# A change to a kernel

A Trainium2 kernel in raw Bass. Each change is traced through the code before it is run; then its result is given, and at the end why.

## The inputs

The reference program's inputs, by name, type and shape:

~~~text
x: float32 [2500, 256]
src: int32 [80000]
dst: int32 [80000]
L0_gnn_W: float32 [4, 256, 64]
L0_gnn_a_src: float32 [4, 64]
L0_gnn_a_dst: float32 [4, 64]
L0_ffn_router_w: float32 [8, 256]
L0_ffn_w1: float32 [8, 256, 256]
L0_ffn_b1: float32 [8, 256]
L0_ffn_w2: float32 [8, 256, 256]
L0_ffn_b2: float32 [8, 256]
L1_gnn_Wq: float32 [256, 256]
L1_gnn_bq: float32 [256]
L1_gnn_Wk: float32 [256, 256]
L1_gnn_bk: float32 [256]
L1_gnn_Wv: float32 [256, 256]
L1_gnn_bv: float32 [256]
L1_gnn_Wo: float32 [256, 256]
L1_gnn_bo: float32 [256]
L1_gnn_W1: float32 [256, 512]
L1_gnn_b1: float32 [512]
L1_gnn_W2: float32 [512, 256]
L1_gnn_b2: float32 [256]
L1_gnn_bn1_g: float32 [256]
L1_gnn_bn1_b: float32 [256]
L1_gnn_bn2_g: float32 [256]
L1_gnn_bn2_b: float32 [256]
L1_ffn_Wr: float32 [256, 8]
L1_ffn_br: float32 [8]
L1_ffn_W1: float32 [8, 256, 512]
L1_ffn_b1: float32 [8, 512]
L1_ffn_W2: float32 [8, 512, 256]
L1_ffn_b2: float32 [8, 256]
L1_ffn_gamma: float32 [256]
L1_ffn_beta: float32 [256]
~~~

## The kernel

This version passes the check below. Parts that the changes do not touch are left out, as marked.

~~~python
from contextlib import ExitStack, contextmanager
import numpy as np
import concourse.bass as bass
from concourse import mybir
F32 = mybir.dt.float32
BF16 = mybir.dt.bfloat16
I32 = mybir.dt.int32
I16 = mybir.dt.int16
U32 = mybir.dt.uint32
F32R = mybir.dt.float32r
ALU = mybir.AluOpType
ACT = mybir.ActivationFunctionType
AX = mybir.AxisListType
ENG = mybir.EngineType
P = 128
# ... lines 16 to 18 left out
NT = -(-N // P)
NP = NT * P
# ... lines 21 to 24 left out
E = 80000
# ... lines 26 to 30 left out
GT = 4
GE = GT * P
NG = -(-E // GE)
# ... lines 34 to 36 left out
GC = len(GROUPS)
GP = GROUPS[0]
# ... lines 39 to 66 left out
class Phase:
    used = []
    def __init__(self, nc, ctx, tag):
        self.nc, self.ctx, self.tag = nc, ctx, tag
    def sb(self, name, shape, dt=F32, side="left"):
        return self.ctx.enter_context(self.nc.sbuf_tensor(f"{self.tag}_{name}", shape, dt, side=side))
    def ps(self, name, shape, dt=F32):
        return self.ctx.enter_context(self.nc.psum_tensor(f"{self.tag}_{name}", shape, dt))
    def sem(self, name):
        sem = self.ctx.enter_context(self.nc.semaphore(f"{self.tag}_{name}"))
        self.used.append(sem)
        return sem
# ... lines 79 to 85 left out
        self.eng, self.sem, self.count = eng, sem, 0
# ... lines 87 to 113 left out
def front(nc, s, io, w, loads, esed, parts, H):
# ... lines 115 to 119 left out
    with ExitStack() as ctx:
# ... lines 121 to 128 left out
        less, one = m.sb("less", [GP, GC, NP], BF16), m.sb("one", [GP, 1], BF16)
# ... lines 130 to 132 left out
        before, passed, entered = m.sb("before", [NT - 1, NG - 1]), m.sb("passed", [NT - 1, NS]), m.sb("entered", [NT - 1, FULL])
# ... lines 134 to 141 left out
        mean, gap, var, std, rstd, shift = (m.sb(n, [P, NT]) for n in ("mean", "gap", "var", "std", "rstd", "shift"))
# ... lines 143 to 159 left out
        with nc.Block() as block:
            @block.gpsimd
            def _(pool):
                exact = dict(allow_small_or_imprecise_dtypes=True)
                pool.memset(s.ident[:, :], 0.0).then_inc(ident_zero, 1)
                pool.memset(one[:, :], 1.0).then_inc(row_set, 1)
# ... lines 166 to 178 left out
                pool.iota(s.lane_row[:, :], [[1, P]], base=0, channel_multiplier=0, **exact).then_inc(consts_set, 1)
                pool.iota(s.tile_base[:, :], [[P, NT]], base=0, channel_multiplier=0, **exact).then_inc(consts_set, 1)
                pool.memset(ones[:, :], 1.0).then_inc(consts_set, 1)
                pool.wait_ge(groups_ready, 1)
                for a in range(NT):
                    pool.indirect_dma_start(out=s.near[:, a, :], out_offset=None, in_=io["dst"].rearrange("(g e) -> g e", e=NEAR),
                                            in_offset=bass.IndirectOffsetOnAxis(ap=s.group_int[:, a:a + 1], axis=0)).then_inc(s.near_gathered, 16)
# ... lines 186 to 191 left out
            def _(sp):
# ... lines 193 to 206 left out
                sp.dma_start(end_int[:, :], io["dst"][0:(NG - 1) * GE].rearrange("(a g e) -> a g e", a=1, e=GE)[:, :, GE - 1], **slow).then_inc(ends_in, 16)
# ... lines 208 to 217 left out
            def _(act):
# ... lines 219 to 231 left out
                def normalized(tiles):
                    for a in tiles:
                        act.activation(s.xn[:, a, :], s.x[:, a, :], ACT.Identity, scale=rstd[:, a:a + 1], bias=shift[:, a:a + 1]).then_inc(xn_early, 1)
# ... lines 235 to 377 left out
            def _(pe):
# ... lines 379 to 404 left out
                for a in range(NT):
                    for c, groups in enumerate(GROUPS):
                        mm = pe.matmul(ps_count[:, a:a + 1], less[0:groups, c, a * P:(a + 1) * P], one[0:groups, :], start=c == 0, stop=c == GC - 1)
# ... lines 408 to 434 left out
def normalize(nc, s, w, tag, loads=(), finish=None, retired=()):
    BANKS = 6
    PARTS = slice(0, 3 * SUB), slice(3 * SUB, NT)
    with ExitStack() as ctx:
        m = Phase(nc, ctx, tag)
        stats = m.sb("stats", [P, NT, 6])
        mean, gap, var, std, rstd, shift = (m.sb(n, [P, NT]) for n in ("mean", "gap", "var", "std", "rstd", "shift"))
# ... lines 442 to 446 left out
        with nc.Block() as block:
# ... lines 448 to 455 left out
            def _(pool):
                for sem in retired:
                    pool.sem_clear(sem)
            @block.vector
            def _(dve):
# ... lines 461 to 466 left out
                def variance(tiles):
# ... lines 468 to 470 left out
                    link(dve.tensor_tensor(gap[:, tiles], stats[:, tiles, 1], stats[:, tiles, 4], ALU.subtract))
                    link(dve.tensor_tensor(gap[:, tiles], gap[:, tiles], gap[:, tiles], ALU.mult))
                    link(dve.tensor_scalar(gap[:, tiles], gap[:, tiles], 0.25, LN_EPS, ALU.mult, ALU.add))
                    link(dve.tensor_tensor(var[:, tiles], stats[:, tiles, 2], stats[:, tiles, 5], ALU.add))
                    link(dve.scalar_tensor_tensor(out=var[:, tiles], in0=var[:, tiles], scalar=1.0 / D, in1=gap[:, tiles], op0=ALU.mult, op1=ALU.add))
# ... lines 476 to 479 left out
                statistics(slice(late.start, late.start + 2))
# ... lines 481 to 484 left out
                statistics(slice(late.start + 2, late.stop))
# ... lines 486 to 490 left out
                for i in range(NB * KB):
                    dve.wait_ge(copied, i + 1)
                    cols = slice((i // KB) * TB, (i // KB + 1) * TB)
                    low_part(dve, w.xt[1][:, i % KB, cols], ps_t[i % BANKS][:, :], w.xt[0][:, i % KB, cols]).then_inc(lows_ready, 1)
            @block.scalar
            def _(act):
# ... lines 497 to 501 left out
                for a in range(PARTS[0].stop):
                    act.activation(s.xn[:, a, :], s.x[:, a, :], ACT.Identity, scale=rstd[:, a:a + 1], bias=shift[:, a:a + 1]).then_inc(xn_ready[0], 1)
# ... lines 504 to 533 left out
def place_score(pool, line, first_edge, node, a, scattered):
    pool.indirect_dma_start(out=line[:, :], out_offset=bass.IndirectOffsetOnAxis(ap=first_edge[:, a:a + 1], axis=0),
                            in_=node[:, a, :], in_offset=None).then_inc(scattered, 16)
def edge_scores(nc, s, block, between, stage, tag, edge, parts, node, node_dram, line, dst_line, dst_start, H, placed):
# ... lines 538 to 542 left out
    with ExitStack() as ctx:
        m = Phase(nc, ctx, tag)
# ... lines 545 to 556 left out
        band_set, gap_set, moved, keys_ready = (m.sem(n) for n in ("band_set", "gap_set", "moved", "keys_ready"))
# ... lines 558 to 563 left out
        def _(pool):
            def place_scores():
# ... lines 566 to 574 left out
                pool.indirect_dma_start(out=dst_start[:, :], out_offset=None, in_=node_dram[:, :],
                                        in_offset=bass.IndirectOffsetOnAxis(ap=s.chunk_dst[:, :], axis=0)).then_inc(scattered, 16)
            each, late = (22, 8) if H == 4 else (14, 10)
            def looked_up(turn, j):
                if isinstance(turn, int) and (turn, j) == (0, 2 * QUAD * GT):
                    pool.wait_ge(moved, 1)
                    return True
                items = j * each // (STAGES * QUAD * GT)
                more = j == 0 or items > (j - 1) * each // (STAGES * QUAD * GT)
# ... lines 584 to 590 left out
        def _(act):
            def load(two, b, first):
                if not first:
                    act.wait_ge(pair_in, two * 16)
                act.dma_start(pair[0:2, b, :, :].rearrange("p i e -> p (i e)"),
                              s.src_pair[:, bass.ds(two * (2 * ITEM * P), 2 * ITEM * P)]).then_inc(pair_in, 16)
# ... lines 597 to 630 left out
        def _(dve):
# ... lines 632 to 636 left out
            def select(it, q, sub):
                dve.wait_ge(looked, it * SUBS + (sub + 1))
                found = ps_e[(q * SUBS + sub) % BANKS][:, :].rearrange("p (t c) -> p t c", c=SLOT)[:, :, 0:C].rearrange("p t (g h) -> p t h g", h=H)
                dve.tensor_reduce(edge[:, bass.ds(it * ITEM + sub * SL, SL), :], found, AX.X, ALU.max).then_inc(picked, 1)
# ... lines 641 to 647 left out
            dve.tensor_scalar(which[:, :], s.lane_row[:, :], LOW - 0.5, s.node_of[:, 0:1], ALU.is_ge, ALU.is_equal).then_inc(which_set, 1)
# ... lines 649 to 651 left out
            own = s.ident[:, LOW:KEYS].unsqueeze(2).broadcast_to([P, HI, H])
            dve.tensor_scalar(keys[:, 0, :, :], own, 1.0, BIG, ALU.subtract, ALU.mult).then_inc(gap_set, 1)
            dve.memset(keys[:, 1:3, :, :], 0.0).then_inc(gap_set, 1)
            dve.wait_ge(gap_set, 2)
            dve.wait_ge(moved, 1)
            for first in range(0, HI, BANK_HI):
                his = slice(first, min(first + BANK_HI, HI))
# ... lines 659 to 672 left out
        def _(pe):
# ... lines 674 to 680 left out
            def look_up(it, q, first):
                pe.wait_ge(hot_ready, it + 1)
                for sub in range(SUBS):
# ... lines 684 to 686 left out
                    for t in range(SL):
                        cols = slice((sub * SL + t) * P, (sub * SL + t + 1) * P)
# ... lines 689 to 709 left out
            with pe.Fori(1, NITEM // lanes - 1) as turn:
                with pe.Fori(0, 2) as two:
                    b = pair[:, bass.ds(two, 1), :, :].rearrange("p a i e -> p (a i) e")
# ... lines 713 to 718 left out
LENT = slice(NT // 2, NT)
STEPS_BOUND = "the staircase's steps stay within these bounds"
def steps_through(nc, s, engine, quad):
    _, (steps,) = nc.values_load_multi_w_load_instructions(
        s.release[0:1, bass.ds(quad, 1)], engines=[engine])
# ... lines 724 to 736 left out
    def before(self, turn, slot, same_set=False):
# ... lines 738 to 742 left out
class Gathers:
    def __init__(self, s, m, tag, order):
        self.order = order
        self.index = m.sb("index", [P, 2, SETS * QUAD * GT], I32)
        self.row_in = s.row_in[tag]
        self.index_ready, self.quad_begun = m.sem("index_ready"), m.sem("quad_begun")
    def landed(self, pool, turn, slot):
        pool.wait_ge(self.row_in[slot % SETS], self.order.before(turn, slot, True) * (16 * QUAD * GT))
    def take_indices(self, pool, s, turn, half):
        pool.sem_inc(self.quad_begun, 1)
        columns = SETS * QUAD * GT
        pool.tensor_copy(self.index[:, half, :], s.src_col[:, bass.ds(turn * (2 * columns) + half * columns, columns)]).then_inc(self.index_ready, 1)
def gather_quad(pool, s, g, turn, slot, groups, free=None):
    tiles = groups * GT if groups == QUAD else LEFT_TILES
# ... lines 757 to 774 left out
    for i in range(tiles):
        if isinstance(turn, int) and (turn, slot) == LAST and i == GT:
            g.landed(pool, turn, OTHER)
        column = slot % SETS * (QUAD * GT) + i
        group_in = g.row_in[(OTHER if isinstance(turn, int) and (turn, slot) == LAST and i >= GT else slot) % SETS]
        pool.indirect_dma_start(out=g.ring[:, slot * QUAD + i // GT, i % GT, :], out_offset=None, in_=s.table[:, :],
                                in_offset=bass.IndirectOffsetOnAxis(ap=g.index[:, slot // SETS, column:column + 1], axis=0)).then_inc(group_in, 16)
class Stage:
    def __init__(self, s, m, tag, order):
        self.order, self.begun = order, 0
        self.index = m.sb("stage_index", [P, 2, STAGES, QUAD * GT], I32)
# ... lines 786 to 793 left out
def gather_ahead(pool, s, stage, place_scores=None, scores_taken=None, looked_up=None):
    tiles = QUAD * GT
    span = STAGES * stage.order.spacing * tiles
    def take_indices(i, half):
        first = stage.order.ahead_quad(i) - (stage.order.spacing - 1)
        columns = s.src_col[:, bass.ds(first * tiles, span)].rearrange("p (b k t) -> p b k t", b=STAGES, t=tiles)
        pool.tensor_copy(stage.index[:, half, :, :], columns[:, :, stage.order.spacing - 1, :]).then_inc(stage.index_ready, 1)
    def gather(i, b, half, first, turn=None):
# ... lines 802 to 804 left out
        for t in range(tiles):
            if turn is not None and looked_up(turn, b * tiles + t):
                pool.sem_inc(stage.quad_begun, 1)
            pool.indirect_dma_start(out=stage.rows[:, b, t, :], out_offset=None, in_=s.table[:, :],
                                    in_offset=bass.IndirectOffsetOnAxis(ap=stage.index[:, half, b, t:t + 1], axis=0)).then_inc(stage.staged[b], 16)
# ... lines 810 to 843 left out
def store_ahead(sp, s, stage, i, b):
    tiles = QUAD * GT
    sp.wait_ge(stage.staged[b], (i + (STAGES - b)) * (16 * tiles // STAGES))
    sp.dma_start(s.ahead[bass.ds(i, 1), :, 0:tiles * stage.rows.shape[3]].rearrange("a p f -> p (a f)"),
                 stage.rows[:, b, :, :].rearrange("p t f -> p (t f)")).then_inc(stage.stored[b], 16)
def edge_weights(nc, s, block, between, g, stage, picks, tag, edge, dst_line, dst_start, acc, best_weight, H, self_loops):
    GH = 4
    groups = H // GH
    with ExitStack() as ctx:
        m = Phase(nc, ctx, tag)
# ... lines 854 to 876 left out
        def _(pool):
            for q in range(RQ):
                if q == RQ - STAGES:
                    stage.all_stored(pool)
                sums = (lambda quad: pool.wait_ge(between.summed, steps_through(nc, s, ENG.Pool, quad - g.order.free))) if q >= g.order.free else None
# ... lines 882 to 927 left out
        def _(dve):
            link = Chain(dve, chain)
            link(dve.memset(carry_row[:, :, :], -BIG))
            for way, flag in enumerate((s.begin_flag, s.end_flag)):
                link(dve.tensor_reduce(pass_col[:, way:way + 1], flag[:, :], AX.X, ALU.min))
                link(dve.tensor_copy(pass_cols[:, way, :], pass_col[:, way:way + 1].broadcast_to([P, H])))
            flip = slice(None, None, -1)
# ... lines 935 to 943 left out
            def carries(way):
                dve.wait_ge(border_turned, way + 1)
                order = slice(None) if way == 0 else flip
# ... lines 947 to 983 left out
                    add_each(heads, lambda h: dve.scalar_tensor_tensor(out=line[:, h, :], in0=line[:, h, :], scalar=NEG, in1=line[:, h, :], op0=ALU.mult, op1=ALU.max))
                add_each(heads, lambda h: dve.tensor_tensor(src_line[:, h, :], src_line[:, h, :], full[:, h, :], ALU.subtract))
                dve.wait_ge(by_head, heads_done[0])
                dve.sem_inc(shifted, 1)
        return CT * len(backs)
def pass_messages(nc, s, block, between, g, stage, backs, tag, weight, most, acc, H, loads=()):
    O = D // H
# ... lines 991 to 996 stand in the diff
        m = Phase(nc, ctx, tag)
        ring, row_in, order = g.ring, g.row_in, g.order
        if most is None:
            pick = m.sb("pick", [P, DEPTH, GT, P])
        else:
            pick = s.xn[:, LENT, :].rearrange("p a d -> p (a d)")[:, 0:DEPTH * GT * P].rearrange("p (b t j) -> p b t j", b=DEPTH, t=GT)
        msg = m.sb("msg", [P, DEPTH, GT, W])
        ps_m = [m.ps(f"ps_m{i}", [P, 512]) for i in range(DEPTH)]
        ps_lane = m.ps("ps_lane", [P, 512])
        lane_row = ps_lane[:, 0:P]
        ps_w = [m.ps(f"ps_w{i}", [P, 512]) for i in range(COPIES)]
# ... lines 1008 to 1013 stand in the diff
            with eng.Fori(1, order.turns + 1) as turn:
                for slot in range(RQ):
                    each(turn, slot, QUAD)
            for turn in range(order.turns + 1, FULL // RQ):
                for slot in range(RQ):
                    each(turn, slot, QUAD)
            for slot in range(FULL % RQ):
# ... lines 1021 to 1023 left out
        def step_values(engine, n, cols, tops, waited):
            _, values = nc.values_load_multi_w_load_instructions(
                s.steps[0:1, bass.ds(n, 1), cols], engines=[engine])
            return [nc.s_assert_within(v, 0, top) if held else nc.s_assert_within(v, 0, top, skip_runtime_bounds_check_because=STEPS_BOUND)
                    for v, top, held in zip(values, tops, waited)]
# ... lines 1029 to 1041 left out
        def _(pool):
            def lead(turn, slot):
                if not isinstance(turn, int):
                    return FAR
                return max(NEARBY, FAR - (turn - (order.turns + 1)) * RQ - slot // 2)
            def gather(turn, slot, groups):
                if not order.is_ahead(turn, slot):
                    gather_quad(pool, s, g, turn, slot, groups, lambda quad: pool.wait_ge(summed, steps_through(nc, s, ENG.Pool, quad - lead(turn, slot))))
            quads(pool, gather)
        @block.sync
# ... lines 1052 to 1057 stand in the diff
            lead = min(3, order.spacing - 1)
            def report(turn, slot, groups):
                if slot + lead < RQ and order.is_ahead(turn, slot + lead):
                    i, first = order.ahead_index(turn, slot + lead), (slot + lead) * QUAD
                    sp.wait_ge(msg_ready, steps_through(nc, s, ENG.SP, turn * RQ + (slot + lead) - RQ))
                    sp.dma_start(ring[:, first:first + QUAD, :, :].rearrange("p a t f -> p (a t f)"),
                                 s.ahead[bass.ds(i, 1), :, 0:QUAD * GT * (D + H)].rearrange("a p f -> p (a f)")).then_inc(ahead_in, 16)
                if order.is_ahead(turn, slot):
                    sp.wait_ge(ahead_in, (order.ahead_index(turn, slot) + 1) * 16)
                elif isinstance(turn, int) and (turn, slot) == LAST:
                    sp.wait_ge(row_in[slot % SETS], order.before(turn, slot, True) * (16 * QUAD * GT) + 16 * GT)
                    sp.sem_inc(rows_landed, 1)
                    sp.wait_ge(row_in[OTHER % SETS], order.before(turn, OTHER, True) * (16 * QUAD * GT) + 16 * GT)
                    sp.sem_inc(rows_landed, 1)
                    return
                else:
                    sp.wait_ge(row_in[slot % SETS], order.before(turn, slot, True) * (16 * QUAD * GT) + 16 * (QUAD * GT if groups == QUAD else LEFT_TILES))
                sp.sem_inc(rows_landed, groups)
            for slot in range(RQ):
                report(0, slot, QUAD)
            quads(sp, report)
            if loads:
                sp.wait_ge(loaded, 16 * len(loads))
        @block.scalar
# ... lines 1082 to 1098 stand in the diff
        @block.vector
# ... lines 1100 to 1105 stand in the diff
            dve.wait_ge(acc_zero, 1)
            dve.wait_ge(near_set, 1)
            def iteration(n, q, fixed):
# ... lines 1109 to 1116 stand in the diff
                    if later(fixed, LATE + 1):
                        dve.wait_ge(added, n - LATE)
                    into = acc[:, bass.ds(tile_late, 1), 0:W].rearrange("p a w -> p (a w)")
                    dve.tensor_tensor(into, into, ps_m[(q - LATE) % DEPTH][:, 0:W], ALU.add).then_inc(added, 1)
                if fixed is None or fixed < NS:
                    dve.wait_ge(rows_landed, group + 1)
                    dve.wait_ge(weight_set, n + 1)
                    shares = ps_w[q % COPIES][:, 0:GT * H].rearrange("p (t h) -> p t h", h=H)
                    dve.tensor_tensor(msg[:, b, :, 0:R].rearrange("p t (h o) -> p t h o", h=H),
                                      ring[:, bass.ds(slot, 1), :, :].rearrange("p a t (h o) -> p (a t) h o", h=H),
                                      shares.unsqueeze(3).broadcast_to([P, GT, H, O + 1]), ALU.mult).then_inc(msg_ready, 1)
            staged(dve, iteration, NS + LATE)
        @block.tensor
        def _(pe):
            def iteration(n, q, fixed):
                b = q % DEPTH
                pe.wait_ge(pick_ready, n + 1)
# ... lines 1134 to 1139 stand in the diff
                    mm = pe.matmul(ps_m[b][:, 0:W], pick[:, b, t, :], msg[:, b, t, :], start=t == 0, stop=t == GT - 1)
                mm.then_inc(summed, 1)
            staged(pe, iteration, NS)
def finish_attention(block, m, s, acc, H):
    O = D // H
    inv = m.sb("inv", [P, NT, H])
    rows = acc[:, :, 0:D + H].rearrange("p a (h o) -> p a h o", h=H)
    inv_chain, shared, kept, finished = (m.sem(n) for n in ("inv_chain", "shared", "kept", "finished"))
    groups = [slice(a, a + FINISH_GROUP) for a in range(0, NT, FINISH_GROUP)]
    @block.vector
    def _(dve):
# ... lines 1151 to 1156 left out
        for i, tiles in enumerate(groups):
            share = s.xn[:, tiles, :].rearrange("p a (h o) -> p a h o", h=H)
            dve.tensor_tensor(share, rows[:, tiles, :, 0:O], inv[:, tiles, :].unsqueeze(3).broadcast_to([P, FINISH_GROUP, H, O]), ALU.mult).then_inc(shared, 1)
# ... lines 1160 to 1164 left out
    def _(act):
        for i, tiles in enumerate(groups):
            act.wait_ge(shared, i + 1)
            act.activation(s.xn[:, tiles, :], s.xn[:, tiles, :], ACT.Relu).then_inc(kept, 1)
    return finished
def first_of_largest(dve, link, values, down8, mask, rank, top, shape):
    link(dve.tensor_reduce(top, values, AX.X, ALU.max))
    link(dve.tensor_tensor(mask, values, top.unsqueeze(2).broadcast_to(shape), ALU.is_equal))
    link(dve.tensor_tensor(mask, mask, down8, ALU.mult))
    link(dve.tensor_reduce(rank, mask, AX.X, ALU.max))
    link(dve.tensor_tensor(mask, mask, rank.unsqueeze(2).broadcast_to(shape), ALU.is_equal))
def experts_and_features(nc, s, w, acc, qkv_loads, score, parts, stage, H):
    X = 8
    O = D // H
    V_BUFS = 3
    PARTS = slice(0, 3 * SUB), slice(3 * SUB, NT)
    last_turn = X * NB
    with ExitStack() as ctx:
        m = Phase(nc, ctx, "moe")
# ... lines 1184 to 1192 left out
        mean, gap, var, std, rstd, shift = (m.sb(n, [P, NT]) for n in ("mean", "gap", "var", "std", "rstd", "shift"))
# ... lines 1194 to 1196 left out
        bias = m.sb("bias", [P, 2, KB])
# ... lines 1198 to 1223 left out
        wide = [P, NT, X]
        with nc.Block() as block:
            @block.gpsimd
            def _(pool):
                for a in range(NT):
                    pool.tensor_tensor(s.x[:, a, :], s.x[:, a, :], s.xn[:, a, :], ALU.add).then_inc(own_added, 1)
                for sem in s.retired:
                    pool.sem_clear(sem)
# ... lines 1232 to 1255 left out
            def _(pe):
                def up(e, j, b, early):
# ... lines 1258 to 1260 left out
                    for f in range(KB):
                        if not early or j * NB + b >= 2:
                            pe.wait_ge(hidden_kept, (turn - 2) * KB + f + 1)
                        cols, rows = slice(f * P, (f + 1) * P), slice(b * TB, (b + 1) * TB)
                        split_products(pe, ps_h[slot * KB + f][:, :], [((w1[0][:, j, kb, cols], w1[1][:, j, kb, cols]), (w.xt[0][:, kb, rows], w.xt[1][:, kb, rows]))
                                                                       for kb in range(KB)]).then_inc(hidden_sum, 1)
                def down(e, j, b, early):
                    turn, slot = e * NB + b, (j * NB + b) % 2
                    pe.wait_ge(hidden_ready, (turn + 1) * KB)
                    for q in range(SUB):
                        if not early or j * NB + b >= 1:
                            pe.wait_ge(y_added, (turn - 1) * SUB + q + 1)
                        rows = slice(q * P, (q + 1) * P)
# ... lines 1274 to 1279 left out
                for b in range(NB):
                    if b >= 4:
                        pe.wait_ge(logits_copied, b - 3)
                    rows = slice(b * TB, (b + 1) * TB)
# ... lines 1284 to 1325 left out
                def product(weights, a, bank):
                    rows = slice(a * P, (a + 1) * P)
# ... lines 1328 to 1360 left out
            def _(act):
                def split_weights(e, j, early):
# ... lines 1363 to 1365 left out
                    act.activation(bias[:, j, :], w.b1[:, bass.ds(e, 1), :].rearrange("p e f -> p (e f)"), ACT.Copy).then_inc(bias_kept, 1)
                    for value, (high, low) in ((w.w1, w1), (w.w2, w2)):
                        high_part(act, high[:, j, :, :].rearrange("p k f -> p (k f)"), value[:, bass.ds(e, 1), :, :].rearrange("p e k f -> p (e k f)")).then_inc(highs_ready, 1)
# ... lines 1369 to 1377 left out
                def two_experts(first, early, last):
                    for k in range(2 * NB):
# ... lines 1380 to 1391 left out
                        for f in range(KB):
# ... lines 1393 to 1396 left out
                            act.activation(hidden[:, slot, f, :], ps_h[slot * KB + f][:, :], ACT.Gelu,
                                           bias=bias[:, j, f:f + 1]).then_inc(hidden_kept, 1)
# ... lines 1399 to 1408 left out
                def normalized(b):
                    for a in range(b * SUB, (b + 1) * SUB):
                        act.activation(s.xn[:, a, :], s.x[:, a, :], ACT.Identity, scale=rstd[:, a:a + 1], bias=shift[:, a:a + 1]).then_inc(xn_ready, 1)
# ... lines 1412 to 1428 left out
            def _(dve):
# ... lines 1430 to 1442 left out
                link(dve.tensor_tensor(rest[:, :, :], logits, top[:, :].unsqueeze(2).broadcast_to(wide), ALU.subtract))
# ... lines 1444 to 1447 left out
                link(dve.tensor_tensor(prob[:, :, :], prob[:, :, :], total[:, :].unsqueeze(2).broadcast_to(wide), ALU.mult))
                down8 = s.down8[:, :].unsqueeze(1).broadcast_to(wide)
                first_of_largest(dve, link, prob[:, :, :], down8, first[:, :, :], rank[:, :], top[:, :], wide)
                link(dve.scalar_tensor_tensor(out=rest[:, :, :].rearrange("p a x -> p (a x)"), in0=first[:, :, :].rearrange("p a x -> p (a x)"),
                                              scalar=-2.0, in1=prob[:, :, :].rearrange("p a x -> p (a x)"), op0=ALU.mult, op1=ALU.add))
                first_of_largest(dve, link, rest[:, :, :], down8, second[:, :, :], rank[:, :], top2[:, :], wide)
# ... lines 1454 to 1458 left out
                link(dve.tensor_tensor(weight[:, :, :], weight[:, :, :], total[:, :].unsqueeze(2).broadcast_to(wide), ALU.mult))
# ... lines 1460 to 1465 left out
                def split_weights(e, j):
                    for i, (value, (high, low)) in enumerate(((w.w1, w1), (w.w2, w2))):
                        dve.wait_ge(highs_ready, 2 * e + i + 1)
                        low_part(dve, low[:, j, :, :].rearrange("p k f -> p (k f)"), value[:, bass.ds(e, 1), :, :].rearrange("p e k f -> p (e k f)"),
# ... lines 1470 to 1474 left out
                def variance(tiles):
# ... lines 1476 to 1478 left out
                    link(dve.tensor_tensor(gap[:, tiles], stats[:, tiles, 1], stats[:, tiles, 4], ALU.subtract))
                    link(dve.tensor_tensor(gap[:, tiles], gap[:, tiles], gap[:, tiles], ALU.mult))
                    link(dve.tensor_scalar(gap[:, tiles], gap[:, tiles], 0.25, LN_EPS, ALU.mult, ALU.add))
                    link(dve.tensor_tensor(var[:, tiles], stats[:, tiles, 2], stats[:, tiles, 5], ALU.add))
                    link(dve.scalar_tensor_tensor(out=var[:, tiles], in0=var[:, tiles], scalar=1.0 / D, in1=gap[:, tiles], op0=ALU.mult, op1=ALU.add))
# ... lines 1484 to 1489 left out
                def lows(b):
                    for kb in range(KB):
                        dve.wait_ge(xt_highs, b * KB + kb + 1)
                        cols = slice(b * TB, (b + 1) * TB)
# ... lines 1494 to 1506 left out
                def two_experts(first, early, last):
                    for k in range(2 * NB):
# ... lines 1509 to 1521 left out
                        for q in range(SUB):
                            a = b * SUB + q
                            dve.wait_ge(y_ready, turn * SUB + q + 1)
                            dve.scalar_tensor_tensor(out=s.x[:, a, :], in0=ps_y[q][:, 0:D], scalar=weight[:, a, bass.ds(e, 1)],
# ... lines 1526 to 1539 left out
                def scores(b):
# ... lines 1541 to 1552 left out
                    tiles = slice(b * SUB, (b + 1) * SUB)
# ... lines 1554 to 1570 left out
def transformer_dense(nc, s, w, loads, acc, score, H):
    O = D // H
    FB = 2 * KB
    with ExitStack() as ctx:
        m = Phase(nc, ctx, "dense")
# ... lines 1576 to 1586 left out
        var, std, scale, shift = (m.sb(n, [P, KB]) for n in ("var", "std", "scale", "shift"))
# ... lines 1588 to 1598 left out
        def block_cols(b):
            return slice(b * TB, (b + 1) * TB)
        with nc.Block() as block:
            @block.sync
            def _(sp):
                for b in range(NB):
                    tiles = slice(b * SUB, (b + 1) * SUB)
# ... lines 1606 to 1610 left out
            def _(pool):
                own_numbers = [sem.num for sem in Phase.used]
                for sem in s.retired:
                    if sem.num not in own_numbers:
                        pool.sem_clear(sem)
            @block.vector
            def _(dve):
# ... lines 1618 to 1636 left out
                for b in range(NB):
                    tiles, by_head = slice(b * SUB, (b + 1) * SUB), [P, SUB, H, O]
                    sums, own = rows[:, tiles, :, 0:O], v[:, tiles, :, 0:O]
                    link(dve.tensor_tensor(sums, sums, inv[:, tiles, :].unsqueeze(3).broadcast_to(by_head), ALU.mult))
                    dve.wait_ge(v_in[b], 16)
                    link(dve.tensor_tensor(own, own, loop[:, tiles, :].unsqueeze(3).broadcast_to(by_head), ALU.mult))
# ... lines 1643 to 1654 left out
                def batch_norm(turn, values, gain, offset, behind):
# ... lines 1656 to 1662 left out
                    link(dve.reciprocal(scale[:, :], std[:, :]))
                    link(dve.tensor_tensor(scale[:, :], scale[:, :], gain, ALU.mult))
                    link(dve.tensor_tensor(shift[:, :], moments[:, :, 0], scale[:, :], ALU.mult))
                    link(dve.tensor_tensor(shift[:, :], offset, shift[:, :], ALU.subtract))
                    if turn == 1:
                        dve.sem_inc(scale_ready, 1)
                    for b in range(NB):
                        for kb in range(KB if turn == 0 else 0):
                            dve.tensor_scalar(values[:, kb, block_cols(b)], values[:, kb, block_cols(b)], scale[:, kb:kb + 1], shift[:, kb:kb + 1],
# ... lines 1672 to 1720 left out
            def _(act):
# ... lines 1722 to 1740 left out
                for b in range(NB):
                    for f in range(FB):
# ... lines 1743 to 1745 left out
                        act.activation(hidden[:, b % 2, f, :], ps[f][:, :], ACT.Relu, bias=w.b1[:, f:f + 1]).then_inc(hidden_kept, 1)
# ... lines 1747 to 1751 left out
                for i in range(NB * KB):
                    values = mid[:, i % KB, block_cols(i // KB)]
                    act.activation(values, values, ACT.Identity, scale=scale[:, i % KB:i % KB + 1], bias=shift[:, i % KB:i % KB + 1]).then_inc(normed, 1)
            @block.tensor
            def _(pe):
# ... lines 1757 to 1775 left out
                for i in range(NB * KB):
# ... lines 1777 to 1780 left out
                    cols = slice(d * P, (d + 1) * P)
                    split_products(pe, ps[4 + i % 4][:, :], [((o_high[:, kb, cols], o_low[:, kb, cols]), (in_high[:, kb, block_cols(b)], in_low[:, kb, block_cols(b)]))
                                                             for kb in range(KB)]).then_inc(proj_ready, 1)
                def up(b):
                    pe.wait_ge(mid_low, (b + 1) * KB)
                    for f in range(FB):
                        if b >= 1:
                            pe.wait_ge(hidden_kept, (b - 1) * FB + f + 1)
                        cols = slice(f * P, (f + 1) * P)
                        split_products(pe, ps[f][:, :], [((w1_high[:, kb, cols], w1_low[:, kb, cols]), (in_high[:, kb, block_cols(b)], in_low[:, kb, block_cols(b)]))
                                                         for kb in range(KB)]).then_inc(hidden_sum, 1)
                def down(b):
                    pe.wait_ge(hidden_ready, (b + 1) * FB)
                    for d in range(KB):
# ... lines 1795 to 1797 left out
                        cols = slice(d * P, (d + 1) * P)
# ... lines 1799 to 1816 left out
def last_layer(nc, s, w, io, loads, late_loads, acc, out):
    X, F = 8, 512
    FB = F // P
    CAPACITY = float(-(-N * 125 // (100 * X)))
    PARTS = slice(0, 2 * SUB), slice(2 * SUB, NT)
    BANKS = 6
    with ExitStack() as ctx:
        m = Phase(nc, ctx, "last")
        mean, gap, var, std, rstd, shift = (m.sb(n, [P, NT]) for n in ("mean", "gap", "var", "std", "rstd", "shift"))
        sums, node_mean = m.sb("sums", [P, NB, KB]), m.sb("node_mean", [P, KB])
        row = [m.sb(f"row{i}", [1, X]) for i in range(3)]
        one, total, share = m.sb("one", [1, 1]), m.sb("total", [1, 1]), m.sb("share", [1, 2])
# ... lines 1829 to 1856 left out
        def block_rows(b):
            return slice(b * TB, (b + 1) * TB)
        with nc.Block() as block:
            @block.sync
            def _(sp):
# ... lines 1862 to 1866 left out
                picks = [bass.ds(nc.values_load(which[0:1, i:i + 1], engines=[ENG.SP], min_val=0, max_val=X - 1,
                                                skip_runtime_bounds_check_because="an index among the experts"), 1) for i in range(2)]
                for i, pick in enumerate(picks):
                    sp.dma_start(w1[:, i, :, :], io["L1_ffn_W1"][pick, :, :].rearrange("e (k p) f -> p (e k) f", p=P)).then_inc(w1_in[i], 16)
                for i, pick in enumerate(picks):
                    sp.dma_start(w2[:, i, :, :], io["L1_ffn_W2"][pick, :, :].rearrange("e (k p) f -> p (e k) f", p=P)).then_inc(w2_in, 16)
                for i, pick in enumerate(picks):
                    sp.dma_start(b1[:, i, :], io["L1_ffn_b1"][pick, :].rearrange("e (k p) -> p (e k)", p=P), allow_slow_non_contiguous=True).then_inc(b1_in, 16)
                for i, pick in enumerate(picks):
                    sp.dma_start(b2[:, i, :], io["L1_ffn_b2"][pick, :].rearrange("e f -> (e f)").partition_broadcast(P)).then_inc(b2_in, 16)
                for b in range(NB):
                    tiles = slice(b * SUB, min((b + 1) * SUB, N // P))
# ... lines 1879 to 1883 left out
            def _(dve):
                link = Chain(dve, chain)
                def variance(of, tiles):
                    link(dve.tensor_tensor(mean[:, tiles], of[:, tiles, 1], of[:, tiles, 4], ALU.add))
                    link(dve.tensor_scalar(mean[:, tiles], mean[:, tiles], 0.5, None, ALU.mult))
                    link(dve.tensor_tensor(gap[:, tiles], of[:, tiles, 1], of[:, tiles, 4], ALU.subtract))
                    link(dve.tensor_tensor(gap[:, tiles], gap[:, tiles], gap[:, tiles], ALU.mult))
                    link(dve.tensor_scalar(gap[:, tiles], gap[:, tiles], 0.25, LN_EPS, ALU.mult, ALU.add))
                    link(dve.tensor_tensor(var[:, tiles], of[:, tiles, 2], of[:, tiles, 5], ALU.add))
                    link(dve.scalar_tensor_tensor(out=var[:, tiles], in0=var[:, tiles], scalar=1.0 / D, in1=gap[:, tiles], op0=ALU.mult, op1=ALU.add))
# ... lines 1894 to 1917 left out
                for turn in range(2):
# ... lines 1919 to 1923 left out
                    link(dve.tensor_reduce(one[:, :], row[0][:, :], AX.X, ALU.max))
                    link(dve.tensor_scalar(row[1][:, :], row[0][:, :], one[:, 0:1], None, ALU.subtract))
# ... lines 1926 to 1962 left out
                def moments(b):
                    tiles = slice(b * SUB, (b + 1) * SUB)
# ... lines 1965 to 1971 left out
                def finish(b):
                    tiles = slice(b * SUB, (b + 1) * SUB)
# ... lines 1974 to 2007 left out
            def _(act):
# ... lines 2009 to 2014 left out
                for a in range(early.stop):
                    act.activation(s.xn[:, a, :], s.x[:, a, :], ACT.Identity, scale=rstd[:, a:a + 1], bias=shift[:, a:a + 1]).then_inc(xn_ready[0], 1)
# ... lines 2017 to 2024 left out
                for turn in range(3):
                    act.wait_ge(shifted, turn + 1)
                    cols = slice(0, X) if turn < 2 else slice(0, 2)
# ... lines 2028 to 2034 left out
                def deviation(b):
                    tiles = slice(b * SUB, (b + 1) * SUB)
                    act.wait_ge(var_ready, b + 1)
                    act.activation(std[:, tiles], var[:, tiles], ACT.Sqrt).then_inc(std_ready, 1)
                for b in range(NB):
                    for i in range(2):
                        turn = b * 2 + i
                        for f in range(FB):
# ... lines 2043 to 2045 left out
                            act.activation(hidden[:, f, :], ps_h[f][:, :], ACT.Gelu, bias=b1[:, i, f:f + 1]).then_inc(hidden_kept, 1)
# ... lines 2047 to 2054 left out
            def _(pe):
# ... lines 2056 to 2074 left out
                def up(turn):
# ... lines 2076 to 2078 left out
                    for f in range(FB):
                        if turn >= 1:
                            pe.wait_ge(hidden_kept, (turn - 1) * FB + f + 1)
                        cols = slice(f * P, (f + 1) * P)
                        split_products(pe, ps_h[f][:, :], [((w1_high[:, i, kb, cols], w1_low[:, i, kb, cols]), (w.xt[0][:, kb, block_rows(b)], w.xt[1][:, kb, block_rows(b)]))
                                                           for kb in range(KB)]).then_inc(hidden_sum, 1)
                def down(turn):
# ... lines 2086 to 2089 left out
                    for q in range(SUB):
                        if b >= 1 and i == 0:
                            pe.wait_ge(y_added, (b - 1) * SUB + q + 1)
                        rows = slice(q * P, (q + 1) * P)
# ... lines 2094 to 2108 left out
def program(nc, io, out):
    s = Shared()
    Phase.used.clear()
    with ExitStack() as ctx:
        m = Phase(nc, ctx, "all")
# ... lines 2114 to 2132 left out
        s.ahead = scratch("ahead", [AHEAD, P, QUAD * GT * (D + 8)])
        s.normalized = scratch("normalized", [NP, D])
        with ExitStack() as graph:
            graph_layers(nc, s, Phase(nc, graph, "graph"), io, acc, score)
        with ExitStack() as weights:
            w, g = Shared(), Phase(nc, weights, "w3")
# ... lines 2139 to 2144 left out
            s.retired = list(Phase.used)
            Phase.used.clear()
            transformer_dense(nc, s, w, loads, acc, score, 8)
        X = 8
        with ExitStack() as weights:
            w, g = Shared(), Phase(nc, weights, "w4")
# ... lines 2151 to 2160 left out
def graph_layers(nc, s, m, io, acc, score):
    s.src_col = m.sb("src_col", [P, ET], I32)
    s.dst_col = m.sb("dst_col", [P, ET])
    s.is_last = m.sb("is_last", [P, ET])
    s.chunk_dst = m.sb("chunk_dst", [P, 1], I32)
    s.lane_row = m.sb("lane_row", [P, P])
    s.tile_base = m.sb("tile_base", [P, NT])
# ... lines 2168 to 2174 left out
    with ExitStack() as layer:
        k = Phase(nc, layer, "l0")
# ... lines 2177 to 2181 left out
        with ExitStack() as weights:
            w, g = Shared(), Phase(nc, weights, "w0")
# ... lines 2184 to 2191 left out
    X, H = 8, 8
    s.table = s.tables[1]
    with ExitStack() as layer:
        k = Phase(nc, layer, "l1")
        parts = k.sb("parts", [P, 3, NT, H], BF16)
        rows = row_orders(nc, s, k, "1")
        with ExitStack() as weights:
            w, g = Shared(), Phase(nc, weights, "w1")
# ... lines 2200 to 2203 left out
            staged = g.sb("staged", [P, STAGES * QUAD, GT, D + H], side="right")
# ... lines 2205 to 2209 left out
                     (w.w1.rearrange("p e k f -> p (e k) f"), io["L0_ffn_w1"].rearrange("e (k p) f -> p (e k) f", p=P)),
                     (w.w2.rearrange("p e k f -> p (e k) f"), io["L0_ffn_w2"].rearrange("e (k p) f -> p (e k) f", p=P)),
                     (w.b1[:, :, :].rearrange("p e k -> p (e k)"), io["L0_ffn_b1"].rearrange("e (k p) -> p (e k)", p=P))]
            qkv_loads = [(w.qkv[:, i, :, :], by_block(io, f"L1_gnn_W{c}")) for i, c in enumerate("qkv")]
            qkv_loads += [(w.bias_rows[:, i, :], all_rows(io[f"L1_gnn_b{c}"])) for i, c in enumerate("qkv")]
            retired = list(Phase.used)
            Phase.used.clear()
            normalize(nc, s, w, "ln1", loads, finish=lambda block, m: finish_attention(block, m, s, acc, 4), retired=retired)
# ... lines 2218 to 2223 stand in the diff
    return Gathers(s, m, "ms" + layer, order), Stage(s, m, "sc" + layer, order)
def edge_layer(nc, s, layer, parts, node, acc, H, self_loops, rows=None):
    with ExitStack() as edges:
        e = Phase(nc, edges, "e" + layer)
        spare = s.xn[:, :, :].rearrange("p a d -> p (a d)")
        room = NT * D // (ET * H)
        edge = spare[:, 0:ET * H].rearrange("p (t h) -> p t h", h=H)
# ... lines 2231 to 2233 left out
        g.ring = e.sb("ring", [P, RING, GT, D + H], side="right")
# ... lines 2235 to 2257 left out
~~~

## The check

Each version is built for the chip and then run in the instruction-level simulator with its race detector on. The run must end, and the outputs must be finite and agree with the reference within bounds. A version can fail by a data race, a semaphore race, a deadlock, NaN or inf, wrong values, a read of memory that it has not written, or a refusal by the build. The simulator fills memory that was never written with NaN and refuses most reads of bytes that still belong to an earlier tile.

## Change 1, to the kernel above

~~~diff
--- before.py
+++ after.py
@@ -991,6 +991,7 @@
     R = D + H
     W = R if most is None else R + H
     TAILS = 0 if most is None else 1
+    OURS = GT // 2 if TAILS else GT
     DEPTH, COPIES = LATE + 1, 2
     pieces = [slice(first, first + ET // 8) for first in range(0, ET, ET // 8)]
     with ExitStack() as ctx:
@@ -1008,6 +1009,10 @@
         near_set, weight_set = m.sem("near_set"), m.sem("weight_set")
         rows_landed, ahead_in, loaded, most_kept = m.sem("rows_landed"), m.sem("ahead_in"), m.sem("loaded"), m.sem("most_kept")
         acc_zero, tail_ready, pick_ready, msg_ready, added = (m.sem(n) for n in ("acc_zero", "tail_ready", "pick_ready", "msg_ready", "added"))
+        offset_set, gap_set, late_pick_ready = (m.sem(n) for n in ("offset_set", "gap_set", "late_pick_ready"))
+        offset = m.sb("offset", [P, GT])
+        one = m.sb("one", [P, 1])
+        gap = m.sb("gap", [P, GT - OURS, P]) if OURS < GT else None
         summed = between.summed
         def quads(eng, each):
             assert RQ % SETS == 0
@@ -1052,6 +1057,8 @@
         def _(sp):
             if loads:
                 sp.wait_ge(between.back_copied, backs)
+                for sem in s.spent:
+                    sp.sem_clear(sem)
             for dst, src in loads:
                 sp.dma_start(dst, src).then_inc(loaded, 16)
             stage.all_stored(sp)
@@ -1082,17 +1089,33 @@
         def _(act):
             def iteration(n, q, fixed):
                 b = q % DEPTH
-                (group,) = step_values(ENG.Activation, n, slice(2, 3), (NG - 1,), (False,))
+                if OURS == GT:
+                    (group,) = step_values(ENG.Activation, n, slice(2, 3), (NG - 1,), (False,))
+                else:
+                    tile, group = step_values(ENG.Activation, n, slice(1, 3), (NT - 1, NG - 1), (False, False))
+                    act.activation(offset[:, OURS:GT], s.dst_col[:, bass.ds(group * GT, GT)][:, OURS:GT], ACT.Identity,
+                                   scale=-1.0, bias=s.tile_base[:, bass.ds(tile, 1)]).then_inc(offset_set, 1)
                 if later(fixed, COPIES):
                     act.wait_ge(msg_ready, n - (COPIES - 1))
                 act.activation(ps_w[q % COPIES][:, 0:GT * H].rearrange("p (t h) -> p t h", h=H), weight[:, bass.ds(group * GT, GT), :],
                                ACT.Copy).then_inc(weight_set, 1)
+                if OURS < GT:
+                    act.wait_ge(offset_set, n + 1)
+                    for t in range(OURS, GT):
+                        wide = act.activation(gap[:, t - OURS, :], s.lane_row[:, :], ACT.Abs, bias=offset[:, t:t + 1])
+                    wide.then_inc(gap_set, 1)
                 if TAILS:
                     if later(fixed, DEPTH):
                         act.wait_ge(summed, n - (DEPTH - 1))
                     act.activation(msg[:, b, :, R:W], most[:, bass.ds(group * GT, GT), :], ACT.Copy).then_inc(tail_ready, 1)
+                if OURS < GT:
+                    act.wait_ge(gap_set, n + 1)
+                    act.activation(pick[:, b, OURS:GT, :], gap[:, :, :], ACT.Relu, scale=-1.0, bias=one[:, 0:1]).then_inc(late_pick_ready, 1)
             act.wait_ge(between.back_copied, backs)
             act.activation(lane_row, s.lane_row[:, :], ACT.Copy).then_inc(near_set, 1)
+            if OURS < GT:
+                act.wait_ge(near_set, 1)
+                act.wait_ge(acc_zero, 2)
             if most is not None:
                 act.wait_ge(most_kept, len(pieces))
             staged(act, iteration, NS)
@@ -1100,6 +1123,8 @@
         def _(dve):
             dve.wait_ge(between.back_copied, backs)
             dve.memset(acc[:, :, :], 0.0).then_inc(acc_zero, 1)
+            if OURS < GT:
+                dve.memset(one[:, :], 1.0).then_inc(acc_zero, 1)
             if most is not None:
                 for cols in pieces:
                     dve.tensor_tensor(most[:, cols, :], most[:, cols, :], s.is_last[:, cols].unsqueeze(2).broadcast_to([P, ET // 8, H]), ALU.mult).then_inc(most_kept, 1)
@@ -1109,8 +1134,8 @@
                 b = q % DEPTH
                 slot, tile, group, tile_late = step_values(ENG.DVE, n, slice(0, 4), (RING - 1, NT - 1, NG - 1, NT - 1), (False, False, True, False))
                 if fixed is None or fixed < NS:
-                    dve.scalar_tensor_tensor(out=pick[:, b, :, :], in0=s.dst_col[:, bass.ds(group * GT, GT)].unsqueeze(2).broadcast_to([P, GT, P]),
-                                             scalar=s.tile_base[:, bass.ds(tile, 1)], in1=lane_row.unsqueeze(1).broadcast_to([P, GT, P]),
+                    dve.scalar_tensor_tensor(out=pick[:, b, 0:OURS, :], in0=s.dst_col[:, bass.ds(group * GT, GT)][:, 0:OURS].unsqueeze(2).broadcast_to([P, OURS, P]),
+                                             scalar=s.tile_base[:, bass.ds(tile, 1)], in1=lane_row.unsqueeze(1).broadcast_to([P, OURS, P]),
                                              op0=ALU.subtract, op1=ALU.is_equal).then_inc(pick_ready, 1)
                 if later(fixed, LATE):
                     dve.wait_ge(summed, n - (LATE - 1))
@@ -1134,6 +1159,8 @@
                 pe.wait_ge(msg_ready, n + 1)
                 if TAILS:
                     pe.wait_ge(tail_ready, n + 1)
+                if OURS < GT:
+                    pe.wait_ge(late_pick_ready, n + 1)
                 if later(fixed, DEPTH):
                     pe.wait_ge(added, n - LATE)
                 for t in range(GT):
@@ -2218,6 +2245,8 @@
             s.retired = list(Phase.used)
             Phase.used.clear()
             experts_and_features(nc, s, w, acc, qkv_loads, score, parts, rows[1], H)
+            s.spent = list(Phase.used)
+            Phase.used.clear()
         edge_layer(nc, s, "1", parts, score, acc, H, True, rows)
 def row_orders(nc, s, m, layer):
     order = Order(2, 5, 1, 3) if layer == "0" else Order(2, 8, 2, 5)
~~~

### Trace

**Step 1, the hunks.**
- Hunk 1: `OURS` is 2 when `most` is given, else 4 (`GT = 4`).
- Hunk 2: three semaphores `offset_set`, `gap_set`, `late_pick_ready`; SBUF tiles `offset [P,4]`, `one [P,1]`, and `gap [P,2,128]` only if `OURS < GT`.
- Hunk 3: SP clears `s.spent` after `back_copied`, under `if loads`.
- Hunk 4: ACT computes `pick[:, b, 2:4, :]` through `offset` and `gap`, and waits at the start for `near_set` 1 and `acc_zero` 2.
- Hunk 5: DVE memsets `one`, with a second increment of `acc_zero`.
- Hunk 6: DVE writes only `pick[:, b, 0:OURS, :]`.
- Hunk 7: PE waits for `late_pick_ready`.
- Hunk 8: `s.spent` takes the list of used semaphores after the experts phase, and the list is emptied.

**Step 2, the arithmetic.** DVE computes `(dst - tile_base) == lane`. ACT computes `offset = -1*dst + tile_base`, `gap = |lane + offset|`, and `pick = Relu(1 - gap)`. With dst 300, tile_base 256 and lane 44, offset is -44, gap 0, pick 1. Lane 45 gives gap 1 and pick 0. Lane 0 gives gap 44 and Relu(-43) = 0. All are integers well below 2^24, so the values match. A padding dst far from the tile also gives 0. `Identity`, `Abs`, `Relu` and `Copy` are cheap functions; the Trainium skill's page "ScalarE: Activation LUTs" names relu, copy, identity and abs as filler in every set, so no missing table entry arises.

**Step 3, step columns and shapes.** DVE reads `slice(0, 4)` as slot, tile, group, tile_late. ACT reads `slice(1, 3)` as tile, group, with tops `NT - 1, NG - 1`; the columns agree. `s.dst_col[:, bass.ds(group * GT, GT)][:, OURS:GT]` is [P,2], as is `offset[:, 2:4]`. `gap[:, t - OURS, :]` takes indices 0 and 1. The final write is [P,2,128] on both sides. `bias=s.tile_base[:, bass.ds(tile, 1)]` is a [P,1] SBUF pointer at a register offset. DVE takes the same slice as its scalar; the printed ACT code has pointer biases at static offsets only, and the experts phase copies a dynamic bias first. The skill states no ban on a register offset there. This stays a small open build risk.

**Step 4, `offset` read after write on ACT.** In iteration n=0 the write increments `offset_set` to 1, and `act.wait_ge(offset_set, n + 1)` waits for 1 before the two Abs instructions. In n=7 the wait is for 8. At NS-1 it is for NS. ACT alone increments, once per iteration, so one increment meets each wait. Can iteration n+1 overwrite `offset` too early? Iteration n waited `gap_set >= n + 1`, on the second Abs; the first is older in the strict FIFO queue. That is closed.

**Step 5, `gap`.** The Relu waits `gap_set >= n + 1`, attached to the last Abs, `wide`. The first Abs has no increment, so its completion rests on the FIFO order of ScalarE. Iteration n+1 then writes `gap` after iteration n's Relu has read it. What separates them? ACT does not wait on `late_pick_ready`; the `msg_ready` wait there concerns an older iteration. Only same-engine order remains: a read followed by a younger write. The page "PSUM — Partial Sum Buffer" states that ScalarE queues are strict FIFO. The measured hazard is reading too early after a write, not this direction. It is therefore judged safe, with some doubt left over how the detector treats it.

**Step 6, `pick` reuse.** With `DEPTH = LATE + 1`, ACT in iteration n waits `summed >= n - (DEPTH - 1)`, which means matmuls through iteration n-DEPTH are complete, the last users of buffer b. This wait sits under `TAILS`, and `OURS < GT` implies TAILS. For n=DEPTH the wait is 1, PE iteration 0. For n below DEPTH the buffer has no earlier user. DVE writes tiles 0:2 and ACT tiles 2:4, so the two never touch the same bytes.

**Step 7, PE's reads.** PE waits `pick_ready`, `msg_ready`, `tail_ready` and `late_pick_ready`, each at n+1. All four tiles of pick are written and visible. In the layer without `most`, OURS is 4 and DVE writes the whole tile as before.

**Step 8, the first write into the shared bytes.** `pick` lies in `s.xn[:, LENT, :]`, which earlier work may hold. ACT waits `between.back_copied`, then `acc_zero` 2, then `most_kept` for all pieces, so it is behind DVE's earlier work as well. The new tiles may lie where an earlier phase had tiles; the same waits precede ACT's writes, and `one` is written after DVE's `back_copied` wait. `one` is read only after `acc_zero` 2, whose second increment is that memset.

**Step 9, `acc_zero`.** DVE still waits `acc_zero, 1`. Both increments are DVE's, in queue order, so the first comes from the acc memset and alone brings the count to 1. ACT's wait for 2 needs both. ACT's `near_set` wait is for its own copy, already issued. No cycle appears.

**Step 10, deadlock.** ACT n needs `msg_ready` n-1 and `summed` n-LATE. PE n needs ACT n. DVE n needs `weight_set` n+1, which ACT issues before its gap work, and `summed` n-LATE+1, which is PE n-LATE and so ACT n-LATE. Every edge points to an older iteration or forward within one. At n=7 with LATE=4, DVE needs PE 3, which needs ACT 3, which needs `msg_ready` 2. No loop results.

**Step 11, the cleared semaphores.** `s.spent` holds what was registered since `Phase.used.clear()` before `experts_and_features`. The gathers' and stage's semaphores come from `row_orders`, before `retired` was taken, so they are not in it. SP clears after `back_copied`, in a later block than the experts. Do phases of layer 1 hold the same numbers? The passing experts phase clears the just-freed `ln1` semaphores with no number check, which shows that freed numbers are not handed out at once. The dense phase later omits these from `s.retired`, consistent with their early clear. The clear depends on `loads` being given in layer 1 and not in layer 0, where `s.spent` does not exist yet; the deciding call is left out.

**Step 12, space.** About 1 KiB and a few bytes per partition are added in the layer with `most`, 20 bytes in the other. The total cannot be formed.

**Step 13, weighing.** No definite fault follows from the printed lines. The riskiest new access is the overwrite of `gap` in iteration n+1 after the Relu of iteration n, closed by ACT's in-order queue. For the write to `pick`, `act.wait_ge(summed, n - (DEPTH - 1))` closes it. Behind these come the unseen `loads` call and the register-offset bias. The forecast is that the version passes.

Verdict before the run: it passes the check (chance of passing: 74 in 100).

### Result

The version passed the check. It also gave the right result on a Trainium2 chip.

## Why change 1 passed

A near version failed with a data race:

~~~text
PsumBankConflict: PSUM bank conflict (core 0): Activation READ(ms1_ps_lane) and the earlier DVE READ(ms1_ps_lane) both use PSUM bank 5, partitions 0-31, and nothing orders them: the earlier instruction is DVE instruction #1786 and engine Activation is only synchronized with DVE instructions through #1785.
[cut]
~~~

From that version to this one:

~~~diff
--- before.py
+++ after.py
@@ -1013,5 +1013,5 @@
         offset = m.sb("offset", [P, GT])
         one = m.sb("one", [P, 1])
-        gap = ps_lane[:, P:P + (GT - OURS) * P].rearrange("p (t j) -> p t j", j=P) if OURS < GT else None
+        gap = m.sb("gap", [P, GT - OURS, P]) if OURS < GT else None
         summed = between.summed
         def quads(eng, each):
@@ -1058,4 +1058,6 @@
             if loads:
                 sp.wait_ge(between.back_copied, backs)
+                for sem in s.spent:
+                    sp.sem_clear(sem)
             for dst, src in loads:
                 sp.dma_start(dst, src).then_inc(loaded, 16)
@@ -1101,5 +1103,5 @@
                     act.wait_ge(offset_set, n + 1)
                     for t in range(OURS, GT):
-                        wide = act.activation(gap[:, t - OURS, :], lane_row, ACT.Abs, bias=offset[:, t:t + 1])
+                        wide = act.activation(gap[:, t - OURS, :], s.lane_row[:, :], ACT.Abs, bias=offset[:, t:t + 1])
                     wide.then_inc(gap_set, 1)
                 if TAILS:
@@ -1109,5 +1111,5 @@
                 if OURS < GT:
                     act.wait_ge(gap_set, n + 1)
-                    act.activation(pick[:, b, OURS:GT, :], gap, ACT.Relu, scale=-1.0, bias=one[:, 0:1]).then_inc(late_pick_ready, 1)
+                    act.activation(pick[:, b, OURS:GT, :], gap[:, :, :], ACT.Relu, scale=-1.0, bias=one[:, 0:1]).then_inc(late_pick_ready, 1)
             act.wait_ge(between.back_copied, backs)
             act.activation(lane_row, s.lane_row[:, :], ACT.Copy).then_inc(near_set, 1)
@@ -2244,4 +2246,6 @@
             Phase.used.clear()
             experts_and_features(nc, s, w, acc, qkv_loads, score, parts, rows[1], H)
+            s.spent = list(Phase.used)
+            Phase.used.clear()
         edge_layer(nc, s, "1", parts, score, acc, H, True, rows)
 def row_orders(nc, s, m, layer):
~~~

The easiest place to break is the PSUM bank of `ps_lane`. DVE reads `lane_row`, a slice of `ps_lane`, in every iteration's `dve.scalar_tensor_tensor` for `pick[:, b, 0:OURS, :]`, and no wait on ACT's gap work holds that read back. ACT now builds its half of `pick` at the same time.

Two choices keep it right: `gap = m.sb("gap", [P, GT - OURS, P])` is in SBUF, and the Abs takes its input from `s.lane_row[:, :]`, also SBUF. ACT's only printed access to `ps_lane` is then the opening copy, which increments `near_set`. DVE waits `near_set` at 1 before its first iteration.

In the near version `gap` was a slice of `ps_lane`, and the Abs read `lane_row`. The message names an Activation READ and the earlier DVE READ of `ms1_ps_lane`, both on bank 5, partitions 0-31, with ACT synchronized only through DVE #1785 while the read is #1786. The DVE side is likely the pick instruction. The ACT side is likely the Abs; the Relu read that bank too.

The rule comes from the message and from the Trainium skill's "PSUM — Partial Sum Buffer": two engines on one bank and quadrant at once collide, reads against reads included, whatever the columns. The near version on a chip: not run.

The trace in hindsight. The forecast was right. Step 5 is false where it says that only same-engine order separates the Relu of iteration n from the next write of `gap`, and step 13 repeats it. Before its Abs instructions, iteration n+1 waits for `offset_set` at n+2. That increment comes from an ACT instruction queued after the Relu, so by the reasoning of step 4 the Relu is complete.

The trace still missed the main risk. It never asked which PSUM banks the new ACT instructions touch, and step 13 ranked the overwrite of `gap` as the riskiest access. Steps 4, 6, 7, 9 and 10 soundly close the new waits and the reuse of `pick`.

The pass settles the register-offset bias in step 3: the build took that bias and the chip's result was right. The reuse of `gap` in step 5 was already closed by the `offset_set` wait. Steps 11 and 12 rested on left-out lines: the call that gives `loads`, and the space total. Step 11's inference about freed semaphore numbers was a guess. The run was accepted without a semaphore race.

To carry over. When work moves from VectorE to ScalarE beside it, list the PSUM banks each engine touches, operands that are only read included. A shared constant in PSUM needs ordering between the two engines, or a copy for one of them in SBUF or in a different PSUM bank or quadrant.
